# A change to a kernel

A Trainium2 kernel in raw Bass. Each change is traced through the code before it is run; then its result is given, and at the end why.

## The inputs

The reference program's inputs, by name, type and shape:

~~~text
x: float32 [16, 256, 256]
ctx_1024: float32 [16, 77, 256]
mask_Bx1xSxS2_bf1: bool [16, 1, 256, 77]
L0_attn_w_Q: float32 [256, 256]
L0_attn_w_K: float32 [256, 256]
L0_attn_w_V: float32 [256, 256]
L0_xattn_Wq: float32 [256, 256]
L0_xattn_bq: float32 [256]
L0_xattn_Wk: float32 [256, 256]
L0_xattn_bk: float32 [256]
L0_xattn_Wv: float32 [256, 256]
L0_xattn_bv: float32 [256]
L0_xattn_Wo: float32 [256, 256]
L0_xattn_bo: float32 [256]
L0_ffn_router_DE: float32 [256, 8]
L0_ffn_w1_eDF: float32 [8, 256, 704]
L0_ffn_w3_eDF: float32 [8, 256, 704]
L0_ffn_w2_eFD: float32 [8, 704, 256]
L0_ffn_ws1_DF: float32 [256, 704]
L0_ffn_ws3_DF: float32 [256, 704]
L0_ffn_ws2_FD: float32 [704, 256]
~~~

## The kernel

This version passes the check below. Parts that the changes do not touch are left out, as marked.

~~~python
import numpy as np
import concourse.bass as bass
from concourse import mybir
from contextlib import ExitStack
F32 = mybir.dt.float32
F16 = mybir.dt.float16
BF16 = mybir.dt.bfloat16
I32 = mybir.dt.int32
U32 = mybir.dt.uint32
U8 = mybir.dt.uint8
ALU = mybir.AluOpType
ACT = mybir.ActivationFunctionType
AX = mybir.AxisListType
NB, S, D = 16, 256, 256
SC = 77
SCP = 80
H, HD = 16, 16
P = 128
TT = S // P
KD = D // P
NE, F = 8, 704
FT = -(-F // P)
FR = F - (FT - 1) * P
NTOK = NB * S
# ... lines 25 to 31 stand in the diff
W2 = FT * D
EW = 2 * W1 + W2
NSLOT = (NTOK + NE * (P - 1)) // P
FH = F // 2
PAD_ROW = NTOK
def frow(ft):
    return P if ft < FT - 1 else FR
A, B, C, E, D_ = range(5)
LAST = NB + D_
def live(stage, i):
    return 0 <= i - stage < NB
class Batch:
# ... lines 44 to 49 left out
    def half(self, per, more):
        return self.j * per + (per * (self.c // 2) + more)
def before_iteration(per, j, i):
    if isinstance(j, int):
        return sum(n * min(max(i - stage, 0), NB) for stage, n in per.items())
    return j * (2 * sum(per.values())) + sum(n * (i - stage) for stage, n in per.items())
class Uses:
    def __init__(self, order, but=()):
        self.order = [u for u in order if u[1] not in but]
        self.per = {s: sum(u[0] == s for u in self.order) for s, _ in self.order}
    def before(self, batch, name):
        at = self.order.index((batch.stage, name))
        here = sum(not isinstance(batch.j, int) or live(s, batch.i) for s, _ in self.order[:at])
        return before_iteration(self.per, batch.j, batch.i) + here
    def after(self, batch, name):
        return self.before(batch, name) + 1
RING = 6
GATHER = 3
SLOTS_AHEAD = RING + 2
class Slot:
    def __init__(self, j, c):
        self.j, self.c, self.ring = j, c, c % RING
        self.s = j * RING + c
    def of(self, more):
        return Slot(self.j, self.c + more)
    def reads(self, more=0):
        return self.j * 16 + 16 * (self.c // RING + more)
    @property
    def exists(self):
        return not isinstance(self.s, int) or 0 <= self.s < NSLOT
def over_slots(eng, step):
# ... lines 81 to 83 left out
    with eng.Fori(0, rounds) as j:
        for c in range(RING):
            step(Slot(j, c + SLOTS_AHEAD))
    for s in range(SLOTS_AHEAD + rounds * RING, NSLOT + 1):
        step(Slot(0, s))
def at_least(eng, sem, value):
    if isinstance(value, int) and value <= 0:
        return
    eng.wait_ge(sem, value)
def decoder_layer(nc, x, ctx, mask, wq, wk, wv, xq, xbq, xk, xbk, xv, xbv, xo, xbo,
                  router, w1, w3, w2, s1, s3, s2, out):
    es = ExitStack()
    with es:
        def sem(name):
            return es.enter_context(nc.semaphore(name))
        TOTAL = 52800
        ALL = es.enter_context(nc.sbuf_tensor("ALL", [P, TOTAL], F32))
        BANKS = es.enter_context(nc.psum_tensor("BANKS", [P, 8, 512], F32))
        top = {"at": 0}
        def part(shape, dt=F32):
            per = int(np.prod(shape[1:]))
            size = {F32: 4, I32: 4, U32: 4, F16: 2, BF16: 2, U8: 1}[dt]
            words = -(-per * size // 32) * 8
            v = ALL[0:shape[0], top["at"]:top["at"] + words]
            top["at"] += words
            assert top["at"] <= TOTAL, top["at"]
            if dt != F32:
                v = v.bitcast(dt)
            v = v[:, 0:per]
            if len(shape) == 2:
                return v
            names = "abcd"[:len(shape) - 1]
            return v.rearrange(f"p ({' '.join(names)}) -> p {' '.join(names)}",
                               **{n: s for n, s in zip(names, shape[1:])})
# ... lines 118 to 120 left out
        onesb = part([P, P], BF16)
        base = part([P, NE])
        e4096 = part([P, NE])
        erow = part([P, NE])
        slot_e = part([1, 64], I32)
        slot_i = part([1, 64], I32)
# ... lines 127 to 145 stand in the diff
        bq, bk = part([P, KD]), part([P, KD])
        bv, bo = part([P, D]), part([P, D])
        mean77 = part([SC, P])
        xa, x1, x2 = part([P, 2, TT, D]), part([P, 2, TT, D]), part([P, 2, TT, D])
        R = part([P, 2, TT, 2 * D])
# ... lines 151 to 167 stand in the diff
        P2 = part([SC, 4, 2, S])
        OT, OT2 = part([P, 4, S]), part([P, 4, S])
        m1, m2 = part([P, TT, H]), part([P, TT, H])
        neg1, neg2 = part([H, S], F16), part([H, S], F16)
        rden = part([P, H])
        tmp = part([P, D])
        attn = part([P, TT, D])
        aT = part([P, KD, S])
# ... lines 176 to 180 left out
        lg = part([P, TT, NE])
        top8, idx8 = part([P, TT, 8]), part([P, TT, 8], U32)
        idxf = part([P, TT])
        oh = part([P, TT, NE], BF16)
        tg, gate = part([P, TT]), part([P, TT])
        pr, prm, posf = part([P, TT, NE]), part([P, TT, NE]), part([P, TT])
# ... lines 187 to 189 left out
        thd, ud = part([P, 2, S]), part([P, 2, S])
        mid = part([P, 2, S])
        midp = [part([P, FT, S], F16) for _ in range(2)]
        P1_flat = P1.rearrange("p a t s -> p (a t s)")
        S1_in, S3_in = (P1_flat[:, n * W1:n * W1 + W1] for n in range(2))
        S2_in = R.rearrange("p a t c -> p (a t c)")[:, 0:W2]
        fill = part([P, NTOK * (NE + 1) // P], I32)
        zrow = part([P, 2 * D // P])
        cnt, cnti, tiles = part([1, NE]), part([1, NE], I32), part([1, NE])
        cum = part([1, NE])
        srow, acc, accb = part([1, 64]), part([1, 2, 64]), part([1, 2, 64])
        qk_d = nc.dram_tensor("qk_parts", [4, D, S], F16, kind="Internal").ap()
        q2_d = nc.dram_tensor("q2_parts", [2, D, S], F16, kind="Internal").ap()
        k2_d = nc.dram_tensor("k2_parts", [2, D, SCP], F16, kind="Internal").ap()
        rows_d = nc.dram_tensor("token_rows", [NTOK + 1, 2 * D], F32, kind="Internal").ap()
        list_d = nc.dram_tensor("token_list", [NTOK * (NE + 1), 1], I32, kind="Internal").ap()
        loaded = sem("weights_loaded")
        q2_split = sem("cross_queries_split")
        shared_hi, shared_lo = sem("shared_weights_high"), sem("shared_weights_split")
        x3_hi, x3_copied = sem("x3T_high_part"), sem("x3T_copied")
# ... lines 210 to 218 stand in the diff
        dram_init = sem("dram_initialised")
        x_in = [sem(f"x_loaded{i}") for i in range(2)]
        ln_v = [sem(f"ln{i}_variance") for i in range(3)]
        ln_r = [sem(f"ln{i}_rstd") for i in range(3)]
        x1_bias = sem("x1_with_output_bias")
# ... lines 224 to 243 left out
        rows_out = [sem(f"rows_written{i}") for i in range(2)]
        dve = sem("vector_chain")
        table, table_chain = sem("slot_table_ready"), sem("slot_table_chain")
        id_in = [sem(f"slot_ids_loaded{i}") for i in range(RING)]
        g_in = [sem(f"slot_rows_gathered{i}") for i in range(RING)]
        y_out = [sem(f"slot_rows_scattered{i}") for i in range(RING)]
        gt_full, gt_free = sem("slot_xT_full"), sem("slot_xT_free")
        h1_full, h3_full = sem("slot_h1_full"), sem("slot_h3_full")
        t_done, u_done, mid_done = sem("slot_tanh"), sem("slot_u"), sem("slot_mid")
        mt_full, mt_free = sem("slot_midT_full"), sem("slot_midT_free")
# ... lines 254 to 260 left out
        A_FREE, A_FULL = Uses(A_ORDER), Uses(A_ORDER, ("P0", "P1"))
        X = Uses([(B, f"max{n}") for n in range(4)] + [(C, f"max{n}") for n in range(2)]
                 + [(B, f"exp{n}") for n in range(4)] + [(C, f"exp{n}") for n in range(2)])
        bankA, bankM = BANKS[:, 5, :], BANKS[:, 4, :]
        CONSTS = 1
        A_WR, A_RD, K_WR, K_RD, C_WR, C_RD = (16 * n for n in (4, 12, 2, 6, 2, 6))
        def plain_wait(eng, sem_, value):
            if isinstance(value, int):
                at_least(eng, sem_, value)
                return
            with eng.register() as r:
                eng.reg_mov(r, value)
                eng.wait_ge(consts, CONSTS)
                eng.wait_ge(sem_, r)
        def split(ap, n):
            return ap.rearrange("p (n s) -> p n s", n=n)
        class Chain:
            def __init__(self, eng, start, sem_=dve):
                self.eng, self.start, self.sem, self.k = eng, start, sem_, 0
            def __call__(self, ins, before_plain=False):
                self.k += 1
                ins.then_inc(self.sem, 1)
                if before_plain:
                    plain_wait(self.eng, self.sem, self.start + self.k)
                else:
                    self.eng.wait_ge(self.sem, self.start + self.k)
        LINKS = {A: 2, B: 9, C: 6, E: 18, D_: 1}
        def over_iterations(eng, body):
            for i in range(6):
                body(0, i)
            with eng.Fori(3, NB // 2) as j:
                for i in range(2):
                    body(j, i)
            for i in range(NB, LAST):
                body(0, i)
        class Iteration:
            def __init__(self, j, i):
                self.j, self.i = j, i
# ... lines 299 to 314 stand in the diff
            for dst, src in ((Wq, wq), (Wk, wk), (Wv, wv)):
                sp.dma_start(dst, src.rearrange("(k p) n -> p k n", p=P)).then_inc(loaded, 16)
            sp.wait_ge(loaded, 3 * 16)
            for dst, src in ((Xk, xk), (Xv, xv), (Xq, xq), (Xo, xo), (Wr, router),
                             (S1_in.rearrange("p (k n) -> p k n", k=KD), s1),
                             (S3_in.rearrange("p (k n) -> p k n", k=KD), s3)):
                sp.dma_start(dst, src.rearrange("(k p) n -> p k n", p=P)).then_inc(loaded_rest, 16)
            sp.dma_start(S2_in[:, 0:(FT - 1) * D].rearrange("p (k n) -> p k n", n=D), s2[0:(FT - 1) * P, :].rearrange("(k p) n -> p k n", p=P)).then_inc(loaded_rest, 16)
            sp.dma_start(S2_in[0:FR, (FT - 1) * D:W2], s2[(FT - 1) * P:F, :]).then_inc(loaded_rest, 16)
            def load(q):
                plain_wait(sp, x1_done, q.n(1, -1))
                sp.dma_start(xa[:, q.par], x[q.b].rearrange("(t p) d -> p t d", p=P)).then_inc(x_in[q.par], 16)
            def load_ctx(q):
                plain_wait(sp, mask_done, q.n(1, -1))
                sp.dma_start(cx[:, q.par], ctx[q.b]).then_inc(c_in[q.par], 16)
                sp.dma_start(mk[:, q.par], mask[q.b, 0].rearrange("(t p) c -> p t c", p=P)).then_inc(c_in[q.par], 16)
            def put_parts(dram, n, part_, sem_, width=S):
                sp.dma_start(dram[n].rearrange("(g p) t -> p g t", p=P)[:, :, 0:width],
                             part_[:, :, 0:width]).then_inc(sem_, 16)
            def stack(dst, dram, order, width, sem_):
                for k in range(2):
                    for n, o in enumerate(order):
                        src = dram[o].rearrange("(g k r) t -> k r g t", k=2, r=HD)[k]
                        sp.dma_start(dst[64 * k + HD * n:64 * k + HD * n + HD, :, 0:width],
                                     src[:, :, 0:width]).then_inc(sem_, 16)
            def stack_a(q):
                plain_wait(sp, a_rd, q.n(A_RD, 0))
                plain_wait(sp, a_free, A_FREE.after(q, "k"))
                for n, p_ in enumerate((qh, ql, kh, kl)):
                    put_parts(qk_d, n, p_, a_wr)
                plain_wait(sp, a_wr, q.n(A_WR, A_WR))
                stack(Q1[:, q.par], qk_d, (0, 1, 0), S, a_rd)
                stack(K1[:, q.par], qk_d, (2, 2, 3), S, a_rd)
            def stack_k2(q):
                plain_wait(sp, k_rd, q.n(K_RD, 0))
                plain_wait(sp, a_free, A_FREE.after(q, "k2"))
                for n, p_ in enumerate((k2h, k2l)):
                    put_parts(k2_d, n, p_, k_wr, SC)
                plain_wait(sp, k_wr, q.n(K_WR, K_WR))
                stack(K2[:, q.par], k2_d, (0, 0, 1), SC, k_rd)
            def stack_q2(q):
                plain_wait(sp, c_rd, q.n(C_RD, 0))
                plain_wait(sp, q2_split, q.n(1, 1))
                put_parts(q2_d, 0, q2h, c_wr)
                put_parts(q2_d, 1, q2l, c_wr)
                plain_wait(sp, c_wr, q.n(C_WR, C_WR))
                stack(Q2, q2_d, (0, 1, 0), S, c_rd)
            def max_row(q, dst, src, sem_):
                plain_wait(sp, m_free, M_FREE.after(q, "maxT"))
                for k in range(2):
                    sp.dma_start(dst[64 * k + KM:64 * k + KM + 1].rearrange("p g s -> p (g s)"),
                                 src[8 * k:8 * k + 8, :]).then_inc(sem_, 16)
            def row_self(q):
                max_row(q, Q1[:, q.par], neg1, mrow1)
            def row_cross(q):
                max_row(q, Q2, neg2, mrow2)
            def rows(q):
                plain_wait(sp, gated_rows, q.n(1, 1))
                plain_wait(sp, ff_free[0], q.n(4, 4))
                sp.dma_start(rows_d[0:NTOK].rearrange("(b t p) c -> b p t c", t=TT, p=P)[q.b],
                             R[:, q.par]).then_inc(rows_out[q.par], 16)
# ... lines 376 to 384 left out
                    load(Batch(A, j, i + 1))
                    load_ctx(Batch(A, j, i + 1))
            load_ctx(Batch(A, 0, 0))
            for i in range(6):
                if i == 0:
# ... lines 390 to 415 stand in the diff
                if isinstance(q.s, int):
# ... lines 417 to 431 stand in the diff
            mm = pe.matmul
            pe.wait_ge(loaded, 3 * 16)
            pe.wait_ge(consts, CONSTS)
            def transpose_tokens(src, bank, full):
                for k in range(KD):
                    for t in range(TT):
                        last = pe.transpose(bank[:, k * S + t * P:k * S + t * P + P],
                                            src[:, t, k * P:k * P + P], ident)
                last.then_inc(full, 1)
            def project_T(bank, W, xT, full, width=S, step=S):
                for g in range(KD):
                    for k in range(KD):
                        last = mm(bank[:, g * step:g * step + width], W[:, k, g * P:g * P + P],
                                  xT[:, k, 0:width], start=(k == 0), stop=(k == KD - 1))
                last.then_inc(full, 1)
            def project(bank, W, xT, full):
                for t in range(TT):
                    for k in range(KD):
                        last = mm(bank[:, t * D:t * D + D], xT[:, k, t * P:t * P + P], W[:, k, :],
                                  start=(k == 0), stop=(k == KD - 1))
                last.then_inc(full, 1)
            def a_use(q, name):
                at_least(pe, a_free, A_FREE.before(q, name))
            def m_use(q, name):
                at_least(pe, m_free, M_FREE.before(q, name))
# ... lines 457 to 460 left out
            def a_q(q):
                a_use(q, "q")
                project_T(bankA, Wq, xTa, a_full)
            def a_k(q):
                a_use(q, "k")
                project_T(bankA, Wk, xTa, a_full)
            def values(q):
                a_use(q, "v")
                project(bankA, Wv, xTa, a_full)
            def ctx_T(q):
                pe.wait_ge(c_in[q.par], q.half(32, 32))
# ... lines 472 to 484 left out
            def ctx_mean(q):
                a_use(q, "mean")
                mm(split(bankA[:, 0:D], H), mean77, V2[:, q.par, :, 0:HD], start=True, stop=True).then_inc(a_full, 1)
# ... lines 488 to 494 left out
            def max_T(q, m, last_use):
                for bank in range(4):
                    pe.wait_ge(s_free[bank], X.after(q, last_use))
# ... lines 498 to 508 left out
            def pv_self(q, w):
                for bank in range(4):
                    pe.wait_ge(s_free[bank], X.after(q, f"exp{w}"))
# ... lines 512 to 519 left out
            def heads_T(q, t):
                use, bank, full = (a_use, bankA, a_full) if q.stage == C else (m_use, bankM, m_full)
# ... lines 522 to 595 left out
            def rank(q):
# ... lines 597 to 602 left out
                mm(bankA[:, 2 * NE:3 * NE], onesb, oh[:, 1, :], start=False, stop=True).then_inc(a_full, 1)
            TERMS = ((0, 0), (1, 0), (0, 1))
# ... lines 605 to 619 left out
            def ff_down(q, n):
# ... lines 621 to 625 left out
                if t == 0:
                    pe.wait_ge(mid_parts, q.n(FT, f + 1))
# ... lines 628 to 635 left out
            def row_ready(q, sem_):
                pe.wait_ge(sem_, q.n(32, 32))
# ... lines 638 to 714 left out
            pe.wait_ge(m_free, NB * len(M_ORDER))
            pe.wait_ge(a_free, NB * len(A_ORDER))
            pe.wait_ge(ff_free[0], NB * 4)
            def slot_xT(q):
                pe.wait_ge(g_in[q.ring], q.reads(1))
                at_least(pe, gt_free, q.s)
                for k in range(KD):
                    last = pe.transpose(BANKS[:, 6, k * P:k * P + P], G[:, q.ring, k * P:k * P + P], ident)
# ... lines 723 to 732 stand in the diff
                at_least(pe, mt_free, q.s)
                for f in range(FT):
                    r = frow(f)
                    last = pe.transpose(BANKS[0:r, 4 + f // 3, (f % 3) * P:(f % 3) * P + P],
                                        mid2[:, f * P:f * P + r], ident)
                last.then_inc(mt_full, 1)
            def slot_down(q, e):
                pe.wait_ge(mt_free, q.s + 1)
# ... lines 741 to 764 stand in the diff
                if before.exists:
                    slot_down(before, entry(before))
            slot_xT(Slot(0, 0))
            over_slots(pe, step)
        @block.scalar
        def _(act):
            def copy(dst, src, sem_, scale=1.0):
                act.activation(dst, src, ACT.Copy, scale=scale).then_inc(sem_, 1)
            def parts_hi(dst, bank, bias, width, step, sem_):
                for g in range(KD):
                    act.activation(dst[:, g, 0:width], bank[:, g * step:g * step + width], ACT.Identity,
                                   bias=bias[:, g:g + 1]).then_inc(sem_, 1)
# ... lines 777 to 779 left out
            def flat(ap):
                return ap.rearrange("p k s -> p (k s)")
            def a_xT(q):
                act.wait_ge(a_full, A_FULL.after(q, "xT"))
                copy(flat(xTa), bankA, a_free)
            def a_hi_part(q, name, dst):
                act.wait_ge(a_full, A_FULL.after(q, name))
                at_least(act, a_wr, q.n(A_WR, 0))
                copy(flat(dst), bankA, a_hi)
            def values(q):
                act.wait_ge(a_full, A_FULL.after(q, "v"))
                for t in range(TT):
                    ins = act.activation(V1[:, t, :, 0:HD], split(bankA[:, t * D:t * D + D], H), ACT.Copy)
                ins.then_inc(a_free, 1)
            def ctx_T(q):
                act.wait_ge(a_full, A_FULL.after(q, "ctxT"))
                copy(cT[:, :, 0:SC], split(bankA[:, 0:KD * SCP], KD)[:, :, 0:SC], a_free)
# ... lines 797 to 800 left out
            def ctx_mean(q):
                act.wait_ge(a_full, A_FULL.after(q, "mean"))
                copy(vmean[:, q.par], bankA[:, 0:D], a_free)
# ... lines 804 to 831 left out
            def attn_T(q):
                act.wait_ge(a_full, A_FULL.after(q, "attnT"))
                copy(flat(aT), bankA, a_free)
            def q_cross(q):
# ... lines 836 to 838 left out
                for dst in (q2h, q2):
                    for g in range(KD):
                        ins = act.activation(dst[:, g, :], bankM[:, g * S:g * S + S], ACT.Identity, bias=bq[:, g:g + 1])
                ins.then_inc(m_free, 1)
            def x3_T(q):
                act.wait_ge(a_full, A_FULL.after(q, "xT"))
                copy(flat(xTp[0]), bankA, x3_hi)
                copy(flat(xTc), bankA, x3_copied)
# ... lines 847 to 849 left out
            def ff(q, f):
# ... lines 851 to 853 left out
                act.activation(thd[0:r, k, :], BANKS[0:r, 6 + k, 0:S], ACT.Tanh, scale=0.5).then_inc(ff_tanh, 1)
            def shared_weights():
                act.wait_ge(loaded_rest, 9 * 16)
                act.activation(flat(S1[0]), S1_in, ACT.Copy)
                act.activation(flat(S3[0]), S3_in, ACT.Copy)
                act.activation(flat(S2[0])[:, 0:(FT - 1) * D], S2_in[:, 0:(FT - 1) * D], ACT.Copy)
                act.activation(flat(S2[0])[0:FR, (FT - 1) * D:W2], S2_in[0:FR, (FT - 1) * D:W2], ACT.Copy)\
                    .then_inc(shared_hi, 1)
                act.wait_ge(shared_lo, 1)
            def body(j, i):
                on = Iteration(j, i)
                if isinstance(j, int) and i == 1:
                    shared_weights()
                on(E, attn_T)
                on(B, values)
                on(E, x3_T)
                on(B, neg, neg1, mrow1)
                on(E, ff, 0)
# ... lines 872 to 877 stand in the diff
                        on(E, gate_tanh)
                        on(E, ff, 3)
                        on(A, a_xT)
                    if h == 4:
                        on(A, a_hi_part, "q", qh)
# ... lines 883 to 899 left out
                on(B, x1_T)
                on(B, q_cross)
            over_iterations(act, body)
            act.wait_ge(dve, NB * sum(LINKS.values()))
            act.wait_ge(ff_free[0], NB * 4)
# ... lines 905 to 929 stand in the diff
        def _(v):
            v.memset(V1.rearrange("p t h d -> p (t h d)"), 0.0).then_inc(pads, 1)
            v.memset(V2.rearrange("p a h d -> p (a h d)"), 0.0).then_inc(pads, 1)
            v.wait_ge(pads, 2)
            v.memset(V1.rearrange("p t h d -> p (t h) d")[:, :, HD], 1.0)
            v.memset(V2.rearrange("p a h d -> p (a h) d")[:, :, HD], 1.0)
            v.memset(K1.rearrange("p a h s -> p (a h s)"), 1.0)
# ... lines 937 to 939 left out
            def sums(n, src, link):
                for t in range(TT):
                    ins = v.bn_stats(st[:, n, t, :], src[:, t, :])
                link(ins, True)
            def moments(n, link):
                for t in range(TT):
                    ins = v.bn_aggr(mv[:, n, t, :], st[:, n, t, :])
                link(ins)
                v.tensor_scalar(ve[:, n, :], mv[:, n, :, 1], EPS, None, ALU.add).then_inc(ln_v[n], 1)
            def a_stats(q, link):
                v.wait_ge(x_in[q.par], q.half(16, 16))
                sums(0, xa[:, q.par], link)
                moments(0, link)
            def a_lo_part(q, n, dst, hi):
                v.wait_ge(a_hi, q.n(2, n + 1))
                at_least(v, a_wr, q.n(A_WR, 0))
                v.tensor_tensor(dst.rearrange("p k s -> p (k s)"), bankA, hi.rearrange("p k s -> p (k s)"),
                                ALU.subtract).then_inc(a_free, 1)
            def parts_lo_bias(dst, bank, bias, hi, width, step, free):
                for g in range(KD):
                    ins = v.scalar_tensor_tensor(dst[:, g, 0:width], bank[:, g * step:g * step + width],
                                                 bias[:, g:g + 1], hi[:, g, 0:width], ALU.add, ALU.subtract)
                ins.then_inc(free, 1)
            def ctx_mask(q, link):
                v.wait_ge(c_in[q.par], q.half(32, 32))
                link(v.tensor_reduce(anyk[:, q.par, :], mk[:, q.par], AX.X, ALU.max))
                v.tensor_scalar(nany[:, q.par, :], anyk[:, q.par, :], -1.0, 1.0, ALU.mult, ALU.add)
                link(v.tensor_scalar(any9, anyk[:, q.par, :], NEG, None, ALU.mult))
                for t in range(TT):
                    ins = v.tensor_scalar(madd[:, q.par, t, 0:SC], mk[:, q.par, t, :], 1.0, any9[:, t:t + 1],
# ... lines 970 to 986 left out
            def normalise(q, t, link, scale=None):
                bank, full, free, nfull, nfree = ((bankA, a_full, a_free, A_FULL, A_FREE) if q.stage == C
# ... lines 989 to 994 left out
                v.tensor_tensor(split(tmp, H), heads[:, :, 0:HD], rden.unsqueeze(2).broadcast_to([P, H, HD]),
                                ALU.mult).then_inc(free, 1)
# ... lines 997 to 1004 left out
            def x1_norm(q):
                v.wait_ge(ln_r[1], q.n(1, 1))
                for t in range(TT):
                    ins = v.tensor_scalar(xn[1][:, t, :], x1[:, q.par, t, :], mv[:, 1, t, 0:1], rstd[:, 1, t:t + 1],
                                          ALU.subtract, ALU.mult)
                ins.then_inc(ln_x[1], 1)
# ... lines 1011 to 1021 left out
            def x2_sum(q):
                v.wait_ge(a_full, A_FULL.after(q, "out"))
                v.wait_ge(x1_bias, q.n(1, 1))
                v.tensor_tensor(x2[:, q.par], split(bankA, TT), x1[:, q.par], ALU.add).then_inc(a_free, 1)
# ... lines 1026 to 1030 left out
            def route(q, link):
                v.wait_ge(a_full, A_FULL.after(q, "route"))
                v.tensor_copy(lg.rearrange("p t e -> p (t e)"), bankA[:, 0:TT * NE]).then_inc(a_free, 1)
                plain_wait(v, a_free, A_FREE.after(q, "route"))
# ... lines 1035 to 1040 left out
                for t in range(TT):
                    ins = v.tensor_scalar(oh[:, t, :], erow, idxf[:, t:t + 1], None, ALU.is_equal)
                ins.then_inc(onehot, 1)
            def rank(q, link):
# ... lines 1045 to 1047 left out
                v.tensor_tensor(base, base, bankA[:, 2 * NE:3 * NE], ALU.add).then_inc(a_free, 1)
# ... lines 1049 to 1055 left out
            def shared_weights():
# ... lines 1057 to 1060 left out
                hi, lo = (w.rearrange("p k n -> p (k n)") for w in S2)
                full, last = slice(0, (FT - 1) * D), slice((FT - 1) * D, W2)
                v.tensor_tensor(lo[:, full], S2_in[:, full], hi[:, full], ALU.subtract)
                v.tensor_tensor(lo[0:FR, last], S2_in[0:FR, last], hi[0:FR, last], ALU.subtract).then_inc(shared_lo, 1)
            def x3_lo(q):
                v.wait_ge(x3_copied, q.n(1, 1))
                v.tensor_tensor(xTp[1].rearrange("p k s -> p (k s)"), bankA, xTp[0].rearrange("p k s -> p (k s)"),
                                ALU.subtract).then_inc(a_free, 1)
            def ff(q, f, link):
                k, r = f % 2, frow(f)
                v.wait_ge(ff_tanh, q.n(FT, f + 1))
                link(v.scalar_tensor_tensor(ud[0:r, k, :], thd[0:r, k, :], 1.0, BANKS[0:r, 6 + k, 0:S],
                                            ALU.add, ALU.mult))
                at_least(v, mid_parts, q.n(FT, f - 1))
                v.scalar_tensor_tensor(mid[0:r, k, :], ud[0:r, k, :], 0.5, BANKS[0:r, 6 + k, S:2 * S],
                                       ALU.mult, ALU.mult).then_inc(ff_free[k], 1)
            def ff_out(q, link):
                v.wait_ge(ff_full[0], q.n(4, 4))
                at_least(v, rows_out[q.par], q.half(16, 0))
                v.tensor_tensor(R[:, q.par, :, D:2 * D], split(BANKS[:, 6, :], TT), x2[:, q.par], ALU.add)\
                    .then_inc(ff_free[0], 1)
                link(v.tensor_copy(one_tok, tokf[:, 0:1]))
            def slot_table():
                link = Chain(v, 0, table_chain)
                link(v.tensor_tensor(cnt, base[0:1], e4096[0:1], ALU.subtract))
                link(v.tensor_scalar(cnt, cnt, 1.0, float(P - 1), ALU.max, ALU.add))
# ... lines 1087 to 1090 left out
                for e in range(1, NE):
                    link(v.tensor_tensor(cum[:, e:e + 1], cum[:, e:e + 1], cum[:, e - 1:e], ALU.add))
                link(v.memset(acc.rearrange("p a s -> p (a s)"), 0.0))
                for e in range(NE):
                    link(v.tensor_scalar(accb[:, 0, :], srow, cum[:, e:e + 1], None, ALU.is_ge))
                    link(v.tensor_tensor(acc[:, 0, :], acc[:, 0, :], accb[:, 0, :], ALU.add))
                    link(v.scalar_tensor_tensor(acc[:, 1, :], accb[:, 0, :], tiles[:, e:e + 1], acc[:, 1, :],
                                                ALU.mult, ALU.add))
                link(v.tensor_tensor(accb[:, 1, :], srow, acc[:, 1, :], ALU.subtract))
                link(v.tensor_scalar(accb[:, 1, :], accb[:, 1, :], float(P), None, ALU.mult))
# ... lines 1101 to 1109 stand in the diff
                on = Iteration(j, i)
                if isinstance(j, int) and i == LAST - 1:
                    slot_table()
                link = Chain(v, before_iteration(LINKS, j, i))
                if isinstance(j, int) and i == 1:
                    v.wait_ge(tables, 1)
                    shared_weights()
                for h in range(H):
# ... lines 1118 to 1141 left out
                on(E, rank, link)
                on(B, ctx_mask, link)
                on(A, a_lo_part, 1, kl, kh)
                on(B, ctx_k)
                on(B, ctx_v)
                on(B, x1_tile, 0, link)
# ... lines 1148 to 1153 stand in the diff
                on(E, ff, 5, link)
                want = sum(n for stage, n in LINKS.items() if not isinstance(j, int) or live(stage, i))
                assert link.k == want, (link.k, want, i)
            over_iterations(v, body)
            def slot_u(q):
                v.wait_ge(t_done, q.s + 1)
                at_least(v, mid_done, q.s)
                v.scalar_tensor_tensor(split(u2, 2), split(th2, 2), 1.0, BANKS[:, 0:2, 0:FH], ALU.add, ALU.mult)\
                    .then_inc(u_done, 1)
                v.wait_ge(u_done, q.s + 1)
                v.wait_ge(h3_full, q.s + 1)
                at_least(v, mt_full, q.s)
                v.scalar_tensor_tensor(split(mid2, 2), split(u2, 2), 0.5, BANKS[:, 2:4, 0:FH], ALU.mult, ALU.mult)\
                    .then_inc(mid_done, 1)
            def slot_y(q):
# ... lines 1169 to 1179 stand in the diff
            k = [0]
            def made(ins):
                k[0] += 1
                ins.then_inc(chain_c, 1)
                g.wait_ge(chain_c, k[0])
# ... lines 1185 to 1192 left out
            def make_tables():
# ... lines 1194 to 1199 left out
                made(g.iota(erow, [[1, NE]], base=0, channel_multiplier=0, allow_small_or_imprecise_dtypes=True))
                made(g.iota(e4096, [[NTOK, NE]], base=0, channel_multiplier=0, allow_small_or_imprecise_dtypes=True))
# ... lines 1202 to 1205 left out
                made(g.iota(fill, [[0, NTOK * (NE + 1) // P]], base=PAD_ROW, channel_multiplier=0))
# ... lines 1207 to 1210 left out
            def rstd_of(q, n):
                plain_wait(g, ln_v[n], q.n(1, 1))
                g.tensor_tensor(rstd[:, n, :], ve[:, n, :], mhalf, ALU.pow).then_inc(ln_r[n], 1)
            def norm(q, n, src):
                rstd_of(q, n)
                if n == 2:
                    plain_wait(g, gated_rows, q.n(1, 0))
                plain_wait(g, ln_r[n], q.n(1, 1))
                for t in range(TT):
                    ins = g.tensor_scalar(xn[n][:, t, :], src[:, q.par, t, :], mv[:, n, t, 0:1], rstd[:, n, t:t + 1],
                                          ALU.subtract, ALU.mult)
                ins.then_inc(ln_x[n], 1)
            def bias_x1(q):
                plain_wait(g, ln_x[1], q.n(1, 1))
                g.tensor_tensor(x1[:, q.par], x1[:, q.par], bo.unsqueeze(1).broadcast_to([P, TT, D]), ALU.add)\
                    .then_inc(x1_bias, 1)
            def ff_parts(q, f):
                k, r = f % 2, frow(f)
                if f == 0:
                    plain_wait(g, ff_full[0], q.n(4, 0))
                plain_wait(g, ff_free[k], q.n(4 - k, f // 2 + 1))
                g.tensor_copy(midp[0][0:r, f, :], mid[0:r, k, :]).then_inc(mid_hi, 1)
                plain_wait(g, mid_hi, q.n(FT, f + 1))
                g.tensor_tensor(midp[1][0:r, f, :], mid[0:r, k, :], midp[0][0:r, f, :], ALU.subtract)\
                    .then_inc(mid_parts, 1)
            def q_cross(q):
                plain_wait(g, m_free, M_FREE.after(q, "q"))
                g.tensor_tensor(q2l, q2, q2h, ALU.subtract).then_inc(q2_split, 1)
            def gate_rows(q):
                plain_wait(g, gated, q.n(1, 1))
                g.tensor_scalar(gate, tg, 0.5, 0.5, ALU.mult, ALU.add).then_inc(gate_made, 1)
                plain_wait(g, rows_out[q.par], q.half(16, 0))
                plain_wait(g, gate_made, q.n(1, 1))
                for t in range(TT):
                    ins = g.tensor_scalar(R[:, q.par, t, 0:D], xn[2][:, t, :], gate[:, t:t + 1], None, ALU.mult)
                ins.then_inc(gated_rows, 1)
            def list_tokens(q):
                plain_wait(g, pos_ready, q.n(1, 1))
# ... lines 1249 to 1271 left out
            for half in rows_out:
                g.wait_ge(half, 16 * NB // 2)
            def gather(q):
                plain_wait(g, id_in[q.ring], q.reads(1))
                plain_wait(g, y_ready, q.s - RING + 1)
                g.indirect_dma_start(out=G[:, q.ring, :], out_offset=None, in_=rows_d,
                                     in_offset=bass.IndirectOffsetOnAxis(ap=idt[:, q.ring:q.ring + 1], axis=0))\
                    .then_inc(g_in[q.ring], 16)
            def scatter(q):
                plain_wait(g, y_ready, q.s + 1)
                g.indirect_dma_start(out=out, out_offset=bass.IndirectOffsetOnAxis(ap=idt[:, q.ring:q.ring + 1], axis=0),
                                     in_=y2[:, q.ring, :], in_offset=None, bounds_check=NTOK - 1, oob_is_err=False)\
                    .then_inc(y_out[q.ring], 16)
# ... lines 1285 to 1292 left out
            for r in range(RING):
                g.wait_ge(y_out[r], 16 * ((NSLOT - r + RING - 1) // RING))
# ... lines 1295 to 1320 left out
~~~

## The check

Each version is built for the chip and then run in the instruction-level simulator with its race detector on. The run must end, and the outputs must be finite and agree with the reference within bounds. A version can fail by a data race, a semaphore race, a deadlock, NaN or inf, wrong values, a read of memory that it has not written, or a refusal by the build. The simulator fills memory that was never written with NaN and refuses most reads of bytes that still belong to an earlier tile.

## Change 1, to the kernel above

~~~diff
--- before.py
+++ after.py
@@ -25,7 +25,7 @@
 EPS = 1e-5
 SCALE = float(HD) ** -0.5
 NEG = 1e9
-HP = 2 * HD * 1
+HP = 2 * HD
 KM = 3 * HD
 KX = KM + 1
 W1 = KD * F
@@ -127,19 +127,29 @@
         idt = part([P, RING], I32)
         slot_n = part([1, 64], I32)
         consts_end = top["at"]
-        experts = ALL[:, consts_end:consts_end + NE * EW]
+        RAW = 2
+        raw_at = [consts_end + EW * n for n in (0, 1, 0, 1, RAW + NE - 2, RAW + NE - 1, 0, 1)]
+        raw = [ALL[:, at:at + EW] for at in raw_at]
+        top["at"] = consts_end + RAW * EW
+        experts = ALL[:, top["at"]:top["at"] + NE * EW].bitcast(F16)
         EARLY = 2
-        top["at"] = consts_end + NE * EW
+        SPLIT_AFTER = {0: 2, 1: 3, 3: 4, 4: 5, 5: 6, 6: 7}
+        top["at"] = consts_end + (RAW + NE) * EW
         G = part([P, RING, 2 * D])
-        gT = part([P, 2, KD, P])
+        gTp = [part([P, 2, KD, P], F16) for _ in range(2)]
         th2 = part([P, F])
         u2 = part([P, F])
         mid2 = part([P, F])
-        midT = part([P, FT, P])
+        midTp = [part([P, FT, P], F16) for _ in range(2)]
         y2 = part([P, RING, D])
-        top["at"] = consts_end + EARLY * EW
+        top["at"] = consts_end + RAW * EW
         Wq, Wk, Wv = (part([P, KD, D]) for _ in range(3))
-        Xq, Xk, Xv, Xo = (part([P, KD, D]) for _ in range(4))
+        Xq, Xk, Xv = (part([P, KD, D]) for _ in range(3))
+        Q1, K1 = part([P, 2, H // 2, S], F16), part([P, 2, H // 2, S], F16)
+        V1 = part([P, TT, H, HP])
+        xTa = part([P, KD, S])
+        assert top["at"] >= consts_end + (RAW + EARLY) * EW
+        Xo = part([P, KD, D])
         Wr = part([P, KD, NE])
         S1, S3 = ([part([P, KD, F], F16) for _ in range(2)] for _ in range(2))
         S2 = [part([P, FT, D], F16) for _ in range(2)]
@@ -151,17 +161,15 @@
         xn = [part([P, TT, D]) for _ in range(3)]
         st, mv = part([P, 3, TT, 6]), part([P, 3, TT, 2])
         ve, rstd, mhalf = part([P, 3, TT]), part([P, 3, TT]), part([P, TT])
-        xTa, xTb = part([P, KD, S]), part([P, KD, S])
+        xTb = part([P, KD, S])
         xTc = part([P, KD, S])
         xTp = [part([P, KD, S], F16) for _ in range(2)]
         qh, ql, kh, kl = (part([P, KD, S], F16) for _ in range(4))
         q2h, q2l = (part([P, KD, S], F16) for _ in range(2))
         q2 = part([P, KD, S])
         k2h, k2l = (part([P, KD, SCP], F16) for _ in range(2))
-        Q1, K1 = part([P, 2, H // 2, S], F16), part([P, 2, H // 2, S], F16)
         Q2 = part([P, H // 2, S], F16)
         K2 = part([P, 2, H // 2, SCP], F16)
-        V1 = part([P, TT, H, HP])
         V2 = part([SC, 2, H, HP])
         vmean = part([P, 2, D])
         P1 = part([P, 8, TT, S])
@@ -210,9 +218,9 @@
         mid_hi, mid_parts = sem("mid_high_part"), sem("mid_split")
         loaded_rest = sem("weights_after_qkv_loaded")
         loaded2 = sem("bias_loaded")
-        early = sem("early_experts_loaded")
-        late = [sem(f"expert{e}_loaded") for e in range(NE)]
-        experts_ready = sem("experts_ready")
+        expert_in = [sem(f"expert{e}_loaded") for e in range(NE)]
+        expert_hi, expert_split = sem("experts_high_parts"), sem("experts_split")
+        gt_hi, mt_hi = sem("slot_xT_high_part"), sem("slot_midT_high_parts")
         consts, tables = sem("constants_made"), sem("tables_made")
         pads, padded = sem("zeros_of_paddings"), sem("paddings_made")
         chain_c = sem("constants_chain")
@@ -299,16 +307,33 @@
             def __call__(self, stage, step, *args):
                 if not isinstance(self.j, int) or live(stage, self.i):
                     step(Batch(stage, self.j, self.i), *args)
-        def load_expert(eng, e, sem_):
-            o = e * EW
-            eng.dma_start(experts[:, o:o + W1].rearrange("p (k n) -> p k n", k=KD),
-                          w1[e].rearrange("(k p) n -> p k n", p=P)).then_inc(sem_, 16)
-            eng.dma_start(experts[:, o + W1:o + 2 * W1].rearrange("p (k n) -> p k n", k=KD),
-                          w3[e].rearrange("(k p) n -> p k n", p=P)).then_inc(sem_, 16)
-            eng.dma_start(experts[:, o + 2 * W1:o + 2 * W1 + (FT - 1) * D].rearrange("p (k n) -> p k n", n=D),
-                          w2[e, 0:(FT - 1) * P, :].rearrange("(k p) n -> p k n", p=P)).then_inc(sem_, 16)
-            eng.dma_start(experts[0:FR, o + 2 * W1 + (FT - 1) * D:o + EW],
-                          w2[e, (FT - 1) * P:F, :]).then_inc(sem_, 16)
+        def load_expert(eng, e):
+            def arrive(first, weights):
+                size = D * len(range(0, weights.shape[0], P)) if weights.shape[1] == D else W1
+                eng.dma_start(raw[e][:, first:first + size].rearrange("p (k n) -> p k n", n=weights.shape[1]),
+                              weights.rearrange("(k p) n -> p k n", p=P)).then_inc(expert_in[e], 16)
+            arrive(0, w1[e])
+            arrive(W1, w3[e])
+            arrive(2 * W1, w2[e, 0:(FT - 1) * P, :])
+            eng.dma_start(raw[e][0:FR, EW - D:EW], w2[e, (FT - 1) * P:F, :]).then_inc(expert_in[e], 16)
+        MID_PIECES = ((P, 0, 3), (P, 3, FT - 1), (FR, FT - 1, FT))
+        def mid_bank(r, f0, f1):
+            return BANKS[0:r, 4 + f0 // 3, (f0 % 3) * P:(f0 % 3 + f1 - f0) * P]
+        def expert_pieces(e):
+            for rows_, a, b in ((P, 0, EW - D), (FR, EW - D, EW)):
+                at = 2 * EW * e
+                yield raw[e][0:rows_, a:b], experts[0:rows_, at + a:at + b], experts[0:rows_, at + EW + a:at + EW + b]
+        def expert_high(act, e):
+            act.wait_ge(expert_in[e], 64)
+            for w, hi, _ in expert_pieces(e):
+                ins = act.activation(hi, w, ACT.Copy)
+            ins.then_inc(expert_hi, 1)
+        def expert_low(v, e):
+            v.wait_ge(expert_in[e], 64)
+            v.wait_ge(expert_hi, e + 1)
+            for w, hi, lo in expert_pieces(e):
+                ins = v.tensor_tensor(lo, w, hi, ALU.subtract)
+            ins.then_inc(expert_split, 1)
         @block.sync
         def _(sp):
             sp.dma_start(xa[:, 0], x[0].rearrange("(t p) d -> p t d", p=P)).then_inc(x_in[0], 16)
@@ -390,26 +415,25 @@
                     sp.wait_ge(padded, 1)
                 if i == 5:
                     for e in range(EARLY):
-                        load_expert(sp, e, early)
+                        load_expert(sp, e)
                 body(0, i)
             with sp.Fori(3, NB // 2 - 1) as j:
                 for i in range(2):
                     body(j, i)
             for i in range(NB - 2, LAST):
                 body(0, i, i + 1 < NB)
+                if i >= LAST - 2:
+                    e = EARLY + i - (LAST - 2)
+                    sp.wait_ge(expert_split, e - 1)
+                    load_expert(sp, e)
             sp.wait_ge(table, 1)
             for half in listed:
                 sp.wait_ge(half, 32 * NB // 2)
-            sp.wait_ge(early, 64 * EARLY)
-            sp.sem_inc(experts_ready, 1)
             def load_ids(q):
                 plain_wait(sp, y_out[q.ring], q.reads())
                 at = slot_i[0:1, q.s:q.s + 1] if isinstance(q.s, int) else slot_i[0:1, bass.ds(q.s, 1)]
                 r = sp.value_load(at, min_val=0, max_val=NTOK * (NE + 1) - P)
                 sp.dma_start(idt[:, q.ring:q.ring + 1], list_d[bass.ds(r, P), :]).then_inc(id_in[q.ring], 16)
-            def expert_ready(e):
-                sp.wait_ge(late[e], 64)
-                sp.sem_inc(experts_ready, 1)
             def step(q):
                 if q.exists:
                     load_ids(q)
@@ -417,15 +441,12 @@
                     if q.s == RING - 1:
                         for half in rows_out:
                             sp.wait_ge(half, 16 * NB // 2)
-                        for e in range(EARLY, NE):
-                            load_expert(sp, e, late[e])
-                        expert_ready(EARLY)
-                        expert_ready(EARLY + 1)
-                    if RING <= q.s < SLOTS_AHEAD:
-                        expert_ready(EARLY + 2 + q.s - RING)
-                    if q.s == SLOTS_AHEAD - 1:
-                        for e in range(EARLY + 2 + SLOTS_AHEAD - RING, NE):
-                            expert_ready(e)
+                        load_expert(sp, 4)
+                        load_expert(sp, 5)
+                    if RING <= q.s < RING + 2:
+                        e = 6 + q.s - RING
+                        sp.wait_ge(expert_split, e - 3)
+                        load_expert(sp, e)
             over_slots(sp, step)
         @block.tensor
         def _(pe):
@@ -723,10 +744,11 @@
                 last.then_inc(gt_full, 1)
             def slot_up(q, e, first, bank, full):
                 for n in range(2):
-                    for k in range(KD):
-                        last = mm(BANKS[:, bank + n, 0:FH], gT[:, q.ring % 2, k, :],
-                                  experts[:, bass.ds(e + (first + k * F + n * FH), FH)],
-                                  start=(k == 0), stop=(k == KD - 1))
+                    for m, (w, xp) in enumerate(TERMS):
+                        for k in range(KD):
+                            last = mm(BANKS[:, bank + n, 0:FH], gTp[xp][:, q.ring % 2, k, :],
+                                      experts[:, bass.ds(e + (w * EW + first + k * F + n * FH), FH)],
+                                      start=(m == k == 0), stop=(m == 2 and k == KD - 1))
                 last.then_inc(full, 1)
             def slot_midT(q):
                 pe.wait_ge(mid_done, q.s + 1)
@@ -741,24 +763,24 @@
                 at_least(pe, y_ready, q.s)
                 for f in range(FT):
                     r = frow(f)
-                    last = mm(BANKS[:, 7, 0:D], midT[0:r, f, :],
-                              experts[0:r, bass.ds(e + (2 * W1 + f * D), D)],
-                              start=(f == 0), stop=(f == FT - 1))
+                    for m, (w, xp) in enumerate(TERMS):
+                        last = mm(BANKS[:, 7, 0:D], midTp[xp][0:r, f, :],
+                                  experts[0:r, bass.ds(e + (w * EW + 2 * W1 + f * D), D)],
+                                  start=(f == m == 0), stop=(f == FT - 1 and m == 2))
                 last.then_inc(y_full, 1)
-            def entry(q, of=slot_e, low=0, high=(NE - 1) * EW):
+            def entry(q, of=slot_e, low=0, high=(NE - 1) * 2 * EW):
                 at = of[0:1, q.s:q.s + 1] if isinstance(q.s, int) else of[0:1, bass.ds(q.s, 1)]
                 return pe.value_load(at, min_val=low, max_val=high)
             def step(q):
                 after, before = q.of(1), q.of(-1)
+                if before.exists:
+                    slot_midT(before)
                 if q.exists:
                     e = entry(q)
-                    plain_wait(pe, experts_ready, entry(q, slot_n, 1, NE))
+                    plain_wait(pe, expert_split, entry(q, slot_n, 1, NE))
                     pe.wait_ge(gt_free, q.s + 1)
                     at_least(pe, u_done, q.s)
                     slot_up(q, e, 0, 0, h1_full)
-                if before.exists:
-                    slot_midT(before)
-                if q.exists:
                     slot_up(q, e, W1, 2, h3_full)
                 if after.exists:
                     slot_xT(after)
@@ -872,6 +894,8 @@
                 on(E, ff, 1)
                 on(E, ff, 2)
                 on(C, neg, neg2, mrow2)
+                if isinstance(j, int) and i >= LAST - 3 and i < LAST - 3 + EARLY:
+                    expert_high(act, i - (LAST - 3))
                 for h in range(H):
                     on(B, exp_head, h)
                     if h == 1:
@@ -905,25 +929,28 @@
             act.wait_ge(m_free, NB * len(M_ORDER))
             act.wait_ge(a_free, NB * len(A_ORDER))
             act.wait_ge(table, 1)
+            for half in rows_out:
+                act.wait_ge(half, 16 * NB // 2)
             def slot_xT(q):
                 act.wait_ge(gt_full, q.s + 1)
-                copy(gT[:, q.ring % 2].rearrange("p k s -> p (k s)"), BANKS[:, 6, 0:KD * P], gt_free)
+                copy(flat(gTp[0][:, q.ring % 2]), BANKS[:, 6, 0:KD * P], gt_hi)
             def slot_tanh(q):
                 act.wait_ge(h1_full, q.s + 1)
                 at_least(act, u_done, q.s)
                 act.activation(split(th2, 2), BANKS[:, 0:2, 0:FH], ACT.Tanh, scale=0.5).then_inc(t_done, 1)
             def slot_midT(q):
                 act.wait_ge(mt_full, q.s + 1)
-                act.activation(midT[:, 0:3, :].rearrange("p f s -> p (f s)"), BANKS[:, 4, 0:3 * P], ACT.Copy)
-                act.activation(midT[:, 3:FT - 1, :].rearrange("p f s -> p (f s)"), BANKS[:, 5, 0:2 * P], ACT.Copy)
-                act.activation(midT[0:FR, FT - 1, :], BANKS[0:FR, 5, 2 * P:3 * P], ACT.Copy).then_inc(mt_free, 1)
+                for n, (r, f0, f1) in enumerate(MID_PIECES):
+                    copy(flat(midTp[0][0:r, f0:f1, :]), mid_bank(r, f0, f1), mt_hi)
             def step(q):
+                if q.of(-1).exists:
+                    slot_midT(q.of(-1))
                 if q.exists:
                     slot_tanh(q)
-                if q.of(-1).exists:
-                    slot_midT(q.of(-1))
                 if q.of(1).exists:
                     slot_xT(q.of(1))
+                if isinstance(q.s, int) and q.s in SPLIT_AFTER:
+                    expert_high(act, SPLIT_AFTER[q.s])
             slot_xT(Slot(0, 0))
             over_slots(act, step)
         @block.vector
@@ -1101,9 +1128,9 @@
                 link(v.scalar_tensor_tensor(accb[:, 0, :], acc[:, 0, :], float(NTOK), accb[:, 1, :], ALU.mult, ALU.add))
                 link(v.tensor_copy(slot_i, accb[:, 0, :]))
                 link(v.tensor_scalar(acc[:, 0, :], acc[:, 0, :], float(NE - 1), None, ALU.min))
-                link(v.tensor_scalar(accb[:, 0, :], acc[:, 0, :], float(2 - EARLY), 1.0, ALU.add, ALU.max))
+                link(v.tensor_scalar(accb[:, 0, :], acc[:, 0, :], 1.0, 1.0, ALU.add, ALU.max))
                 link(v.tensor_copy(slot_n, accb[:, 0, :]))
-                link(v.tensor_scalar(acc[:, 0, :], acc[:, 0, :], float(EW), None, ALU.mult))
+                link(v.tensor_scalar(acc[:, 0, :], acc[:, 0, :], float(2 * EW), None, ALU.mult))
                 link(v.tensor_copy(slot_e, acc[:, 0, :]))
                 v.memset(one_tok2, 0.0).then_inc(table, 1)
             def body(j, i):
@@ -1148,6 +1175,8 @@
                 on(B, x1_tile, 1, link)
                 on(B, x1_stats, link)
                 on(B, x1_norm)
+                if isinstance(j, int) and i >= LAST - 3 and i < LAST - 3 + EARLY:
+                    expert_low(v, i - (LAST - 3))
                 on(E, ff, 4, link)
                 on(C, attn_tile, 0, link)
                 on(C, attn_tile, 1, link)
@@ -1169,11 +1198,28 @@
                 v.wait_ge(y_full, q.s + 1)
                 at_least(v, y_out[q.ring], q.reads())
                 v.tensor_tensor(y2[:, q.ring, :], BANKS[:, 7, 0:D], G[:, q.ring, D:2 * D], ALU.add).then_inc(y_ready, 1)
+            def slot_midT(q):
+                for n, (r, f0, f1) in enumerate(MID_PIECES):
+                    v.wait_ge(mt_hi, q.s * 3 + (n + 1))
+                    hi, lo = (p_[0:r, f0:f1, :].rearrange("p f s -> p (f s)") for p_ in midTp)
+                    ins = v.tensor_tensor(lo, mid_bank(r, f0, f1), hi, ALU.subtract)
+                ins.then_inc(mt_free, 1)
+            def slot_xT(q):
+                v.wait_ge(gt_hi, q.s + 1)
+                hi, lo = (p_[:, q.ring % 2].rearrange("p k s -> p (k s)") for p_ in gTp)
+                v.tensor_tensor(lo, BANKS[:, 6, 0:KD * P], hi, ALU.subtract).then_inc(gt_free, 1)
             def step(q):
+                if q.of(-1).exists:
+                    slot_midT(q.of(-1))
                 if q.exists:
                     slot_u(q)
+                if q.of(1).exists:
+                    slot_xT(q.of(1))
                 if q.of(-1).exists:
                     slot_y(q.of(-1))
+                if isinstance(q.s, int) and q.s in SPLIT_AFTER:
+                    expert_low(v, SPLIT_AFTER[q.s])
+            slot_xT(Slot(0, 0))
             over_slots(v, step)
         @block.gpsimd
         def _(g):
~~~

### Trace

**1. Hunks in order.**
- `HP = 2 * HD`: same value, 32.
- Layout: `RAW = 2` fp32 staging regions, `experts` becomes fp16 high and low parts, `gT`/`midT` become pairs `gTp`/`midTp`. `Q1, K1, V1, xTa` move forward; `xTb` and other parts shift.
- Semaphores: `early`, `late`, `experts_ready` go; `expert_in`, `expert_hi`, `expert_split`, `gt_hi`, `mt_hi` come.
- `load_expert`, `expert_pieces`, `expert_high` (ACT), `expert_low` (DVE), `MID_PIECES`, `mid_bank`.
- SP: loads 0,1 at i=5; 2,3 at i=18,19; 4,5 at slot 5; 6,7 at slots 6,7.
- PE: three-term `slot_up`/`slot_down`, `slot_midT` moved first, wait on `expert_split`.
- ACT and DVE: splits at i=17,18 and after slots 0,1,3,4,5,6; high copies on ACT, low subtractions on DVE. Slot table scaled to `2 * EW`.

**2. Space.** W1=1408, W2=1536, EW=4352 words. Slot buffers: G 3072, gTp 512, th2/u2/mid2 2112, midTp 768, y2 1536, sum 8000. The slot top is consts_end + 43520 + 8000 = consts_end + 51520 words, or 206080 bytes, against 211200. That leaves 5120 bytes (1280 words) for constants. Printed constants take 64+24+192+8 = 288 words; lines 118 to 120 are left out, so the exact sum cannot be formed. The layer's start is unchanged and its parts are only reordered.

**3. Do experts 0 and 1 overwrite live data?** Their parts land at consts_end+2EW to +4EW. Wq,Wk,Wv 1536 + Xq,Xk,Xv 1536 + Q1,K1 4096 + V1 1024 + xTa 512 = 8704 = 2*EW, so the assert holds exactly. LAST=20. Stage B is last live at i=16; the splits run at i=17 and 18. ACT at i=17 first runs `on(E, attn_T)`, which waits on `a_full` from PE's work of that iteration. The Trainium skill's TensorE page says matmuls complete in program order, so the i=16 readers are finished. DVE follows through `expert_hi`.

**4. Staging reuse.** raw regions for e=0..7 are 0,1,0,1,8,9,0,1. SP at i=18 waits `expert_split, e - 1` = 1 before loading 2 over raw 0; at i=19 it waits 2 for expert 3. Loads 6 and 7 wait 3 and 4. Expert 6's parts go to region 8, where raw[4] sat: could ACT's high copy overtake DVE's read of raw[4]? ACT splits 6 after step 5, whose tanh waits `u_done` ≥ 5, raised in DVE step 4, later than `expert_low(4)` after step 3. Expert 7: ACT step 6 waits `u_done` ≥ 6, from DVE step 5, after `expert_low(5)`. Ordered both times.

**5. Late destinations.** Experts 2 and 3 fall on Xo, S1, S3, S2, biases, xa, x1, x2 and the head of R. `act.wait_ge(half, 16 * NB // 2)` comes first: 128 = 8 batches × 16 per half. SP waits the same before loading 4 and 5. Closed by those waits.

**6. Deadlock over the split schedule?** `cnt` is at least 1 per expert, so slot s names an expert no higher than s. Slot 2 needs split 3, done after step 0; slot 4 needs expert 4, split after step 3; slot 7 needs expert 7, split after step 6. ACT's split 4 needs SP's slot 5, and `load_ids` for slots 0 to 5 waits on zero reads. Expert 6's load follows `load_ids(6)`, which needs the scatter of slot 0, finished from DVE step 1. PE step s performs midT(s-1), up(s), xT(s+1), down(s-1); ACT and DVE step s consume just those. No cycle appears.

**7. Indices and counts.** `slot_e` reaches 7*8704=60928 fp16 elements; `w * EW` reaches the low half. `arrive` gives 1408, 1408, 1280 columns, and the last piece starts at EW-D=4096. Four DMAs make 64. The last D columns are loaded, split and read on 64 rows only. `start=(m == k == 0)` opens each bank once and the stop is on the last term.

**8. `gTp` and bank 6.** ACT copies and increments `gt_hi`; DVE waits `gt_hi, q.s + 1`, subtracts and increments `gt_free`; PE waits `gt_free`. One ACT instruction, then one DVE instruction: bank 6 has one user at a time.

**9. `midTp` and banks 4, 5.** The pieces are (P,0,3), (P,3,5), (FR,5,6). `mid_bank` gives bank 4 columns 0:384, bank 5 columns 0:256, and bank 5 columns 256:384 on partitions 0:64. ACT does:
`copy(flat(midTp[0][0:r, f0:f1, :]), mid_bank(r, f0, f1), mt_hi)`
three times with no wait between. DVE does `v.wait_ge(mt_hi, q.s * 3 + (n + 1))` per piece.
Slot 0: mt_hi=1 lets DVE read bank 4 while ACT reads bank 5, which is harmless. mt_hi=2 lets DVE read bank 5 columns 0:256 on all partitions. What then holds ACT's third copy, bank 5 on partitions 0:64, away? It needs nothing from DVE and raises mt_hi to 3 only when it ends. DVE asks for 3 only before its own third piece.

**10. Does that pair count as a conflict?** Both are reads and the columns are disjoint, so no byte is corrupted by ordinary ordering. The Trainium skill's PSUM page, however, counts two engines in one bank and 32-partition quadrant at once as a collision, ScalarE read with VectorE read at disjoint columns included, with wrong data for the readers. Partitions 0 to 63 share two quadrants here.
Rough timing, using the VectorE page's cycle table and setting ACT's first completion at 0: ACT's second ends near 360 ns and its third near 610 ns; DVE's first piece ends near 525 ns. DVE's bank 5 read therefore starts while ACT's third copy runs. The pattern repeats with 3s+2 for each of the 39 slots (slot 20: values 61, 62, 63; slot 38: 115, 116, 117).

**11. Other reuse of these banks.** PE `slot_midT` waits `mt_free` ≥ s, raised after DVE has seen all three `mt_hi`. `midTp` is rewritten only after `mt_full` of the next slot, which PE issues after `slot_down`. Both are sound.

**12. Weighing.** Layout, staging, expert waits and slot order hold on the printed lines. The open fault is bank 5: ACT's third copy and DVE's second subtraction are unordered. It would be met at the first slot as a PSUM bank conflict; the doubt is whether the detector counts two reads. The forecast is a race report.

Verdict before the run: it fails with a data race (chance of passing: 37 in 100).

### Result

The version failed with a data race.

~~~text
PsumBankConflict: PSUM bank conflict (core 0): DVE READ(BANKS) and the earlier Activation READ(BANKS) both use PSUM bank 5, partitions 0-31, and nothing orders them: the earlier instruction is Activation instruction #880 and engine DVE is only synchronized with Activation instructions through #879.
Prior Instruction I-12064 : ACT Activation out=[dt.float16@ALL_set+100160:[[105600, 64], [1, 128]]] in=[dt.float32@BANKS_set+2816:[[4096, 64], [1, 128]], 0, 1, 0] func=ActivationFunctionType.Copy  update:S[slot_midT_high_parts]++1
Current Instruction I-14383 : DVE TensorTensor wait:S[slot_midT_high_parts]>=2 out=[dt.float16@ALL_set+100672:[[105600, 128], [1, 256]]] in=[dt.float32@BANKS_set+2560:[[4096, 128], [1, 256]], dt.float16@ALL_set+99904:[[105600, 128], [1, 256]]] op=AluOpType.subtract 
~~~

## Trying a fix

Steps 9 and 10 found this. DVE I-14383 reads bank 5 columns 0:256 after `mt_hi` ≥ 2. ACT I-12064, instruction #880, reads columns 256:384 and raises the third `mt_hi`; DVE is synchronized only through #879. DVE's second piece must wait for the third increment.

~~~diff
--- before.py
+++ after.py
@@ -1201,5 +1201,5 @@
             def slot_midT(q):
                 for n, (r, f0, f1) in enumerate(MID_PIECES):
-                    v.wait_ge(mt_hi, q.s * 3 + (n + 1))
+                    v.wait_ge(mt_hi, q.s * 3 + (1, 3, 3)[n])
                     hi, lo = (p_[0:r, f0:f1, :].rearrange("p f s -> p (f s)") for p_ in midTp)
                     ins = v.tensor_tensor(lo, mid_bank(r, f0, f1), hi, ALU.subtract)
~~~

DVE touches bank 5 only after all three ACT copies of the slot have finished. Its first piece may still overlap them, since it reads bank 4 alone. Each slot still adds three increments and the copies need nothing from DVE's subtractions in that slot, so no count changes and no cycle forms. The main risk is a later fault that the stop in slot 0 hid, likely over left-out layer parts that the larger slot layout covers. Chance of passing: 80 in 100.

The patched version passed the check.

The pass confirms that waiting for the third increment closes the conflict, and no later fault appeared; the version was not run on a chip. The patch cures the fault and adds no needless order: it gives up only the overlap in bank 5, and the third piece's own wait adds nothing. The forecast's "may still overlap them" holds for ACT's second and third copies, as the first piece waits for `q.s * 3 + 1`.

## Why change 1 failed

The deciding rule is in the message and on the Trainium skill's PSUM page: two engines in one bank and quadrant need an order, even for two reads of disjoint columns.

In the slot loop before the change ACT alone read banks 4 and 5, and only its last copy raised `mt_free`. A chip is exposed too: by that page colliding readers raise an error and mostly get wrong data.

The trace in hindsight. The trace's forecast was right. Step 9 decided it, step 10 supplied the rule, and both hold. The recounts hold as well: 39 slots, values 3s+1 to 3s+3, 8704 words up to `xTa`, and 8000 words of slot buffers.

The result settles step 12's doubt whether the detector counts two reads: it does. It also settles step 2's open space sum, since the version built. Step 3 leaned on left-out lines for PE's order within iterations 16 and 17; the patched version's pass showed no fault there. Step 10's times came from a cost table and were not needed, since the checker asks only for an order.

To carry over. When a second engine starts to access PSUM pieces that another engine is still using, group the pieces by bank and quadrant. Check each pair of their accesses there, reads included: either the semaphore value that admits the second engine covers the first engine's access, or the first engine's access waits for the second engine's.
